# A change to a kernel

A Trainium2 kernel in raw Bass. Each change is traced through the code before it is run; then its result is given, and at the end why.

## The inputs

From the reference program:

~~~python
kernel_name = 'mk_flamingo_gated_d1_seqx_r4_d4e787'
~~~

The reference program's inputs, by name, type and shape:

~~~text
x: float32 [4, 512, 512]
ctx_512: float32 [4, 64, 128]
g_xattn: float32 [1]
g_ffn: float32 [1]
L0_xattn_Wq: float32 [512, 512]
L0_xattn_Wkv_expand: float32 [1024, 128]
L0_xattn_Wout: float32 [512, 512]
L0_ffn_gate_w: float32 [8, 512]
L0_ffn_w1: float32 [8, 256, 512]
L0_ffn_w2: float32 [8, 512, 256]
L0_ffn_w3: float32 [8, 256, 512]
L0_ffn_ws1: float32 [256, 512]
L0_ffn_ws2: float32 [512, 256]
L0_ffn_ws3: float32 [256, 512]
~~~

## The kernel

This version passes the check below. Parts that the changes do not touch are left out, as marked.

~~~python
from contextlib import ExitStack
import numpy as np
import concourse.bass as bass
import concourse.mybir as mybir
F32 = mybir.dt.float32
F16 = mybir.dt.float16
I32 = mybir.dt.int32
ALU = mybir.AluOpType
ACT = mybir.ActivationFunctionType
AX = mybir.AxisListType
PE_ENGINE = mybir.EngineType.PE
SP_ENGINE = mybir.EngineType.SP
# ... lines 13 to 15 left out
SK, L = 64, 128
NH, HD = 16, 32
E, INTER = 8, 256
TOK = B * SQ
NT = TOK // P
PER = SQ // P
# ... lines 22 to 31 left out
BLOCKS = LIST // P
# ... lines 33 to 48 left out
def block_program(nc, x, ctx_rows, gates, wq, wkv, wout, gate_w, experts, out):
    with ExitStack() as stack:
# ... lines 51 to 73 left out
        S = part(PER * NH * SK)
# ... lines 75 to 136 left out
        earlier = sb("earlier", [P, P], F16)
# ... lines 138 to 163 left out
        bank = [stack.enter_context(nc.psum_tensor(f"bank{n}", [P, 512], F32)) for n in range(8)]
        score_bank, turn_bank, mm_bank = bank[0:2], bank[2:4], bank[4:8]
# ... lines 166 to 193 left out
        own_step, sent_step, spot_step, row_hot, hots, sends, ld_listed, got0_hi, got0_step, lists_mm, got_ready = (
            sem(n) for n in ("own_step", "sent_step", "spot_step", "row_hot", "hots", "sends", "ld_listed", "got0_hi", "got0_step",
                             "lists_mm", "got_ready"))
# ... lines 197 to 199 left out
        z_mm, base_ready = sem("z_mm"), sem("base_ready")
# ... lines 201 to 267 left out
        def down_bank(f, i):
            if f < B - 2:
                return mm_bank[2 + i % 2]
            return (score_bank[1], mm_bank[2], mm_bank[3], mm_bank[2])[i] if f == B - 2 else mm_bank[3 - i % 2]
        def out_bank(b, i):
            return mm_bank[ATTEND_LAST[i] if isinstance(b, int) and b == B - 1 else i]
# ... lines 274 to 418 left out
        def _(pool):
# ... lines 420 to 427 left out
            pool.affine_select(out=ident[:, :], in_=ident[:, :], compare_op=ALU.not_equal, fill=1.0,
                               base=0, pattern=[[-1, P]], channel_multiplier=1).then_inc(consts, 1)
            pool.affine_select(out=earlier[:, :], in_=earlier[:, :], compare_op=ALU.is_gt, fill=0.0,
                               base=0, pattern=[[1, P]], channel_multiplier=-1).then_inc(consts, 1)
            pool.memset(kbd.bitcast(F32), 0.0).then_inc(consts, 1)
            pool.iota(first_high[:, :], pattern=[[-1, E]], base=E, channel_multiplier=0,
                      allow_small_or_imprecise_dtypes=True).then_inc(consts, 1)
            pool.iota(list_at[:, :], pattern=[[LIST, E]], base=0, channel_multiplier=0,
                      allow_small_or_imprecise_dtypes=True).then_inc(consts, 1)
            pool.iota(seen[:, :], pattern=[[LIST, E]], base=0, channel_multiplier=0,
                      allow_small_or_imprecise_dtypes=True).then_inc(consts, 1)
            pool.affine_select(out=before_e[:, :], in_=before_e[:, :], compare_op=ALU.is_ge, fill=0.0,
                               base=-BLOCKS, pattern=[[-BLOCKS, E]], channel_multiplier=1).then_inc(consts, 1)
            pool.affine_select(out=upto_e[:, :], in_=upto_e[:, :], compare_op=ALU.is_ge, fill=0.0,
                               base=0, pattern=[[-BLOCKS, E]], channel_multiplier=1).then_inc(consts, 1)
            pool.affine_select(out=not_last[:, :], in_=not_last[:, :], compare_op=ALU.is_gt, fill=0.0,
                               base=(E - 1) * BLOCKS, pattern=[[0, 1]], channel_multiplier=-1).then_inc(consts, 1)
            for n in range(2):
                pool.iota(pair[:, n, :, :, 0], pattern=[[P, PER], [0, 2]], base=(n - 2) * SQ - TOK,
                          channel_multiplier=1).then_inc(consts, 1)
            pool.iota(token[:, :], pattern=[[P, PER]], base=(B - 1) * SQ - TOK, channel_multiplier=1,
                      allow_small_or_imprecise_dtypes=True).then_inc(consts, 1)
            pool.iota(along[:, :], pattern=[[1, P]], base=0, channel_multiplier=0,
                      allow_small_or_imprecise_dtypes=True).then_inc(consts, 1)
            pool.iota(down_no[:, :], pattern=[[0, 1]], base=0, channel_multiplier=1,
                      allow_small_or_imprecise_dtypes=True).then_inc(consts, 1)
            pool.iota(spare_at[:, :], pattern=[[P, TILES]], base=0, channel_multiplier=1,
                      allow_small_or_imprecise_dtypes=True).then_inc(consts, 1)
            pool.iota(tile_no[:, :], pattern=[[1, TILES]], base=0, channel_multiplier=0,
# ... lines 457 to 479 left out
            def softmax_mask(b):
# ... lines 481 to 483 left out
                pool.affine_select(out=sv, in_=sv, compare_op=ALU.is_ge, fill=FILL, base=0,
# ... lines 485 to 586 left out
        def _(act):
            def hi(dst, src, scale=1.0):
                return nc.scalar.activation(dst, src, ACT.Copy, scale=scale)
            def fill_k(b):
                for n in range(GH):
                    rows = slice(n * HD, (n + 1) * HD)
                    last = hi(kbdv[rows, :, :, n % 2 * SK:(n % 2 + 1) * SK],
                              kc[rows, :, :, bass.ds(b, 1), :].rearrange("p h g b k -> p h g (b k)"))
                    last.then_inc(k_filled, 1)
# ... lines 596 to 615 left out
            def values_hi(b):
                act.wait_ge(v_mm, b + 1)
                hi(vc[:, 0, b, :], mm_bank[b][:, :], S_KV / (S_CTX * S_W)).then_inc(v_hi, 1)
# ... lines 619 to 631 left out
            def tanh_h(b, i):
                act.wait_ge(h_mm, 4 * b + i + 1)
                nc.scalar.activation(th[:, i % 2, :], mm_bank[i % 2][:, 0:INTER], ACT.Tanh,
# ... lines 635 to 668 left out
            def send_lists(g0, g1):
                act.wait_ge(sent_step, 3)
                for g in range(g0, g1):
# ... lines 672 to 711 left out
            def last_attention(b, f):
# ... lines 713 to 727 left out
                for n, g in enumerate(ATTEND_LAST):
                    act.wait_ge(a_mm, 4 * b + n + 1)
                    hi(aTv[:, 0, g, :], mm_bank[g][:, :], S_A / (S_P * S_KV)).then_inc(a_hi, 1)
# ... lines 731 to 756 left out
            def iteration(b, prev):
# ... lines 758 to 782 left out
                for g in range(NG):
                    act.wait_ge(a_mm, 4 * b + g + 1)
                    hi(aTv[:, 0, g, :], mm_bank[g][:, :], S_A / (S_P * S_KV)).then_inc(a_hi, 1)
# ... lines 786 to 804 left out
            def project_hi(b, g):
                act.wait_ge(q_mm, 4 * b + g + 1)
                hi(qTv[:, 0, g, :], mm_bank[g][:, :], S_Q / (S_LN * S_W)).then_inc(q_hi, 1)
# ... lines 808 to 898 left out
        def _(dve):
# ... lines 900 to 978 left out
            def values_lo(b):
                dve.wait_ge(v_hi, b + 1)
                lo(vc[:, 1, b, :], mm_bank[b][:, :], vc[:, 0, b, :], S_KV / (S_CTX * S_W)).then_inc(v_lo, 1)
            def turn_lo(b, kind, i):
                number, bank_ = turn_no(b, kind, i)
                dve.wait_ge(turned_hi, number)
                turn_halves(lambda dst, src, scale: lo(dst[1], src, dst[0], scale), kind, i, bank_).then_inc(turned_lo, 1)
# ... lines 986 to 1003 left out
            lg_bank = mm_bank[3][:, 0:PER * E].rearrange("p (i e) -> p i e", i=PER)
# ... lines 1005 to 1062 left out
            def hidden(b, i):
# ... lines 1064 to 1066 left out
                V.scalar_tensor_tensor(out=uu[:, s, :], in0=th[:, s, :], scalar=1.0, in1=mm_bank[s][:, 0:INTER],
                                       op0=ALU.add, op1=ALU.mult).then_inc(u_ready, 1)
                dve.wait_ge(u_ready, t + 1)
                V.scalar_tensor_tensor(out=gg[:, i, :], in0=uu[:, s, :], scalar=0.5 * S_G / (S_LN * S_W) ** 2,
                                       in1=mm_bank[s][:, INTER:2 * INTER], op0=ALU.mult,
                                       op1=ALU.mult).then_inc(g_ready, 1)
            def base(b, i):
                t = 4 * b + i
                dve.wait_ge(z_mm, t + 1)
                V.scalar_tensor_tensor(out=x_tile(t), in0=down_bank(b, i)[:, :], scalar=gl[:, 1:2],
                                       in1=x_tile(t), op0=ALU.mult, op1=ALU.add).then_inc(base_ready, 1)
# ... lines 1078 to 1082 left out
            def after_attention(f):
# ... lines 1084 to 1086 left out
                turn_lo(c, "x2", 1)
                norm2(f, 1)
            def feed_forward(f):
# ... lines 1090 to 1093 left out
                turn_lo(c, "x2", 2)
                hidden(f, 1)
                turn_lo(c, "x2", 3)
                turn_lo(c, "g", 0)
# ... lines 1098 to 1100 left out
                turn_lo(c, "x", 0)
                turn_lo(c, "g", 1)
                router_logits(f)
                base(f, 0)
                router_choose(f, 0)
                turn_lo(c, "x", 1)
                hidden(f, 3)
                turn_lo(c, "g", 2)
                router_choose(f, 1)
                turn_lo(c, "x", 2)
                turn_lo(c, "g", 3)
                base(f, 1)
                turn_lo(c, "x", 3)
                base(f, 2)
                base(f, 3)
            def last_attention(b, f):
# ... lines 1117 to 1119 left out
                turn_lo(b, "x2", 2)
                head_sum(b, 0)
                turn_lo(b, "x2", 3)
# ... lines 1123 to 1125 left out
                turn_lo(b, "g", 0)
# ... lines 1127 to 1132 left out
                for n, g in enumerate(ATTEND_LAST):
                    dve.wait_ge(a_hi, 4 * b + n + 1)
                    lo(aTv[:, 1, g, :], mm_bank[g][:, :], aTv[:, 0, g, :], S_A / (S_P * S_KV)).then_inc(a_lo, 1)
                turn_lo(b, "g", 1)
# ... lines 1137 to 1144 left out
                turn_lo(b + 1, "x2", 0)
                aggregate2(b, 1)
                turn_lo(b + 1, "x2", 1)
# ... lines 1148 to 1156 left out
            def last_place(b):
# ... lines 1158 to 1170 left out
                dve.wait_ge(pos_out, b + 1)
                V.tensor_tensor(tiles_e[:, 0, :], seen[:, :], list_at[:, :], ALU.subtract).then_inc(pick_step, 1)
                for k in range(2):
                    dve.wait_ge(route2_step, chosen - 1 + k)
                    last = step(V.tensor_reduce(last_slot[:, k, :], sel[:, k], AX.X, ALU.add))
                dve.wait_ge(pick_step, 1)
                V.tensor_scalar(tiles_i[:, 0, :], tiles_e[:, 0, :], float(P - 1), float(P), ALU.add,
                                ALU.max).then_inc(pick_step, 1)
                dve.wait_ge(route2_step, last)
                V.tensor_scalar(spot_i[:, 0, :], both(last_slot[:, :, :]), 7, None, ALU.arith_shift_right).then_inc(spot_step, 1)
                V.tensor_scalar(spot_i[:, 1, :], both(last_slot[:, :, :]), P - 1, None, ALU.bitwise_and).then_inc(spot_step, 1)
                dve.wait_ge(pick_step, 2)
                V.tensor_scalar(tiles_i[:, 1, :], tiles_i[:, 0, :], 7, None, ALU.arith_shift_right).then_inc(pick_step, 1)
                dve.wait_ge(spot_step, 2)
                V.tensor_copy(spot[:, :, :], spot_i[:, :, :]).then_inc(spot_step, 1)
                dve.wait_ge(pick_step, 3)
                V.tensor_copy(tiles_e[:, 1, :], tiles_i[:, 1, :]).then_inc(pick_step, 1)
            def rows_hot():
                dve.wait_ge(spot_step, 3)
                dve.wait_ge(img_lo, PARTS * len(IMAGE))
                for g in range(2 * PER):
                    V.tensor_scalar(in_row[:, g, :], along16[:, :], spot[:, 1, g:g + 1], None,
                                    ALU.is_equal).then_inc(row_hot, 1)
            def blocks_hot():
                for g in range(2 * PER):
                    V.tensor_scalar(send[:, 0, g, :], along16[:, :], spot[:, 1, g:g + 1], token[:, g % PER:g % PER + 1],
                                    ALU.is_equal, ALU.mult).then_inc(hots, 1)
                    V.tensor_scalar(in_block[:, g, :], along16[:, :], spot[:, 0, g:g + 1], None,
                                    ALU.is_equal).then_inc(hots, 1)
            def pick_tiles():
                dve.wait_ge(pick_step, 4)
                V.tensor_tensor(tiles_e[:, 2, :], tiles_e[:, 1, :], before_e[:, :], ALU.mult).then_inc(pick_step, 1)
                V.tensor_tensor(tiles_e[:, 3, :], tiles_e[:, 1, :], upto_e[:, :], ALU.mult).then_inc(pick_step, 1)
                dve.wait_ge(pick_step, 6)
                V.tensor_reduce(starts[:, 0:2], tiles_e[:, 2:4, :], AX.X, ALU.add).then_inc(pick_step, 1)
                dve.wait_ge(pick_step, 7)
                V.tensor_tensor(starts[:, 2:3], starts[:, 0:1], own[:, 1:2], ALU.add).then_inc(pick_step, 1)
                V.tensor_scalar(past[:, :], tile_no[:, :], starts[:, 1:2], 1.0 / BLOCKS, ALU.is_ge,
                                ALU.mult).then_inc(pick_ready, 1)
                V.scalar_tensor_tensor(out=order16[:, :], in0=starts[:, 1:2], scalar=not_last[:, :], in1=starts[:, 0:1],
                                       op0=ALU.mult, op1=ALU.subtract).then_inc(pick_ready, 1)
                dve.wait_ge(pick_step, 8)
                V.tensor_scalar(pick[:, :], tile_no[:, :], starts[:, 2:3], None, ALU.is_equal).then_inc(pick_ready, 1)
            def listed_before():
                dve.wait_ge(ld_listed, 16)
                V.tensor_copy(got0[:, 0, :], listed[:, :, 0]).then_inc(got0_step, 1)
                dve.wait_ge(got0_hi, 1)
                V.scalar_tensor_tensor(out=got0[:, 2, :], in0=listed[:, :, 1].bitcast(F32), scalar=S_SEND,
                                       in1=got0[:, 1, :], op0=ALU.mult, op1=ALU.subtract).then_inc(got0_step, 1)
            def add_lists():
                dve.wait_ge(got0_step, 2)
                dve.wait_ge(lists_mm, 1)
                V.tensor_tensor(got[:, :, :], score_bank[1][:, 0:3 * P].rearrange("p (v r) -> p v r", v=3), got0[:, :, :],
                                ALU.add).then_inc(got_ready, 1)
            def column(v):
                return score_bank[0][:, v * TILES:(v + 1) * TILES]
            def read_entries():
                dve.wait_ge(entry_mm, 1)
                V.tensor_scalar(entry[:, 0, :], column(0), float(TOK), None, ALU.add).then_inc(entry_ready, 1)
            def read_table():
                V.tensor_copy(tab[0:1, 0, :], score_bank[0][0:1, 3 * TILES:4 * TILES]).then_inc(table_ready, 1)
                V.tensor_scalar(tab[0:1, 1, :], score_bank[0][0:1, 4 * TILES:5 * TILES], 1.0, None,
                                ALU.add).then_inc(table_ready, 1)
            def read_weights():
                V.tensor_copy(found[:, 0, :], column(2)).then_inc(entry_step, 1)
                V.scalar_tensor_tensor(out=found[:, 1, :], in0=column(0), scalar=0.0, in1=spare_at[:, :],
                                       op0=ALU.is_ge, op1=ALU.mult).then_inc(entry_step, 1)
                dve.wait_ge(entry_step, 1)
                V.scalar_tensor_tensor(out=found[:, 2, :], in0=column(1), scalar=1.0, in1=found[:, 0, :],
                                       op0=ALU.mult, op1=ALU.add).then_inc(entry_step, 1)
                dve.wait_ge(entry_step, 2)
                V.scalar_tensor_tensor(out=entry[:, 1, :], in0=column(0), scalar=float(TOK), in1=found[:, 1, :],
                                       op0=ALU.add, op1=ALU.add).then_inc(weight_ready, 1)
                dve.wait_ge(entry_step, 3)
                V.tensor_scalar(weight[:, :], found[:, 2, :], gl[:, 1:2], 1.0 / S_SEND, ALU.mult,
                                ALU.mult).then_inc(weight_ready, 1)
            def last_feed_forward(f):
                c = f + 1
                norm2(f, 1)
                base(f - 1, 0)
# ... lines 1251 to 1258 stand in the diff
                last_place(f)
                hidden(f, 1)
                rows_hot()
# ... lines 1262 to 1273 stand in the diff
                base(f - 1, 3)
                read_weights()
                turn_lo(c, "g", 2)
                hidden(f, 3)
                base(f, 0)
                turn_lo(c, "g", 3)
                base(f, 1)
            def shared_lo_half(h):
                at = E * WE + h * (HALF // 2)
                dve.wait_ge(shared_hi, h + 1)
                lo(arena16[:, at + HALF:at + HALF + HALF // 2], shared_raw[h],
                   arena16[:, at:at + HALF // 2], S_W).then_inc(shared_lo, 1)
            def probabilities_lo(b, i):
                turn_lo(b, "p", 2 * i)
                turn_lo(b, "p", 2 * i + 1)
            def project_lo(b, g):
                dve.wait_ge(q_hi, 4 * b + g + 1)
                lo(qTv[:, 1, g, :], mm_bank[g][:, :], qTv[:, 0, g, :], S_Q / (S_LN * S_W)).then_inc(q_lo, 1)
            def iteration(b, prev):
                if prev is None:
                    head_max(b, 3)
                    head_sum(b, 0)
                else:
                    feed_forward(prev)
                    router_place(prev)
                    head_sum(b, 2)
                for kind, n in mix(b):
                    if kind == "q":
                        project_lo(b + 1, n)
                        if prev is None and n < 2:
                            head_sum(b, n + 1)
                    elif kind == "v":
                        values_lo(n)
                        if n == 0:
                            head_sum(b, 3)
                    else:
                        probabilities_lo(b, n)
                        if prev is not None and n == 0:
                            head_sum(b, 3)
                        if prev is None:
                            statistics1(((11, 12), (13,), (14,), (15,))[n])
                if prev is None:
                    aggregate1(3)
                for g in range(NG):
                    dve.wait_ge(a_hi, 4 * b + g + 1)
                    lo(aTv[:, 1, g, :], mm_bank[g][:, :], aTv[:, 0, g, :], S_A / (S_P * S_KV)).then_inc(a_lo, 1)
                if prev is None:
                    shared_lo_half(0)
                    shared_lo_half(1)
                    dve.wait_ge(gate_hi, 1)
                    lo(gate_s[:, 1].rearrange("p c e -> p (c e)"), gate_raw[:, :],
                       gate_s[:, 0].rearrange("p c e -> p (c e)"), S_W).then_inc(gate_lo, 1)
                head_max(b + 1, 0)
                x1_and_statistics(b, 0)
                if prev is None:
                    bias1(3)
                head_max(b + 1, 1)
                x1_and_statistics(b, 1)
                aggregate2(b, 0)
                norm2(b, 0)
                x1_and_statistics(b, 2)
                turn_lo(b + 1, "x2", 0)
                head_max(b + 1, 2)
                make_x1(b, 3)
            turn_lo(None, "x", 0)
            turn_lo(None, "x", 1)
            wq_low(0)
            turn_lo(None, "x", 2)
            turn_lo(None, "x", 3)
            wq_low(1)
            dve.wait_ge(ld_x1, 16)
            statistics1(range(PER, PER + 2))
            context_lo()
            project_lo(0, 0)
            statistics1(range(PER + 2, 2 * PER))
            aggregate1(2)
            project_lo(0, 1)
            bias1(2)
            keys_lo()
            dve.wait_ge(wout_hi, 1)
# ... lines 1354 to 1362 left out
            turn_lo(0, "x", 0)
            turn_lo(0, "x", 1)
            statistics1(range(10, 11))
            turn_lo(0, "x", 2)
            turn_lo(0, "x", 3)
# ... lines 1368 to 1399 left out
            base(B - 1, 2)
# ... lines 1401 to 1404 left out
            base(B - 1, 3)
# ... lines 1406 to 1410 left out
                    step(it, s)
            for s in range(RING):
                step(ROUNDS - 1, s, turn=s == 0, nxt=s < 2)
        @block.tensor
        def _(pe):
            def product(dst, pairs):
                steps = [(a(u), b(v)) for a, b in pairs for u, v in ((0, 0), (0, 1), (1, 0))]
                for n, (a, b) in enumerate(steps):
                    last = nc.tensor.matmul(dst, a, b, start=n == 0, stop=n == len(steps) - 1)
                return last
            def turn(dst, src, n):
                for c in range(n):
                    last = nc.tensor.transpose(dst[:, c * P:(c + 1) * P], src[:, c * P:(c + 1) * P], ident[:, :])
                return last
            def keys():
                pe.wait_ge(kv_lo, 2)
                for g in range(NG):
                    product(keys_bank(g).rearrange("p (b k) -> p b k", b=B),
                            [(lambda h, g=g: wkv_s[:, h, g * P:(g + 1) * P],
                              lambda h: ctx_s[:, h, :, 0, :])]).then_inc(k_mm, 1)
            def values(b):
                pe.wait_ge(q_lo, NG + b + 1)
                product(mm_bank[b][:, :],
                        [(lambda h, b=b: ctx_s[:, h, b].rearrange("p e k -> p (e k)"),
                          lambda h: wkv_s[:, h, D:2 * D])]).then_inc(v_mm, 1)
            def router(i0, i1):
                for i in range(i0, i1):
                    cols = mm_bank[3][:, i * E:(i + 1) * E]
                    last = product(cols, [(lambda h, c=c, i=i: x2T[:, h, c, i * P:(i + 1) * P],
                                           lambda h, c=c: gate_s[:, h, c, :]) for c in range(DC)])
                return last
            def shared_w(h, c):
                at = E * WE + h * HALF + c * D
                return arena16[:, at:at + D]
            def turn_tile(b, kind, i):
                number, bank_ = turn_no(b, kind, i)
                if turn_after(b, kind, i) > 0:
                    pe.wait_ge(turned_lo, turn_after(b, kind, i))
                elif b is not None:
                    pe.wait_ge(s_copied, 2 * NT)
                src = {"x": xn1, "x2": xn2, "p": S, "g": gg[:, i % PER, :]}[kind]
                n = IC if kind == "g" else DC
                if kind != "g":
                    src = src[:, i * D:(i + 1) * D]
                turn(bank_, src, n).then_inc(turned, 1)
            def split_done(b, kind, i):
                pe.wait_ge(turned_lo, turn_no(b, kind, i)[0])
            def hidden(f, i):
                split_done(f + 1, "x2", i)
                if i >= 2:
                    pe.wait_ge(g_ready, 4 * f + i - 1)
                product(mm_bank[i % 2][:, :], [(lambda h, c=c: x2T[:, h, c, i * P:(i + 1) * P],
                                                lambda h, c=c: shared_w(h, c)) for c in range(DC)]).then_inc(h_mm, 1)
            def turn_g(f, i):
                pe.wait_ge(g_ready, 4 * f + i + 1)
                turn_tile(f + 1, "g", i)
            def down(f, i):
                split_done(f + 1, "g", i)
                if f < B - 2:
                    if i == 1:
                        pe.wait_ge(lg_out, f + 1)
                    if i >= 2:
                        pe.wait_ge(base_ready, 4 * f + i - 1)
                elif (f, i) == (B - 2, 2):
                    pe.wait_ge(lg_out, B)
                elif f == B - 1 or i == 3:
                    pe.wait_ge(base_ready, 4 * f + i - 1)
                product(down_bank(f, i)[:, :], [(lambda h, c=c: gT[:, i, h, c, :],
                                                    lambda h, c=c: shared_w(h, DC + c))
                                                   for c in range(IC)]).then_inc(z_mm, 1)
            def count_pairs(f):
                pe.wait_ge(mask_ready, f + 1)
                if not isinstance(f, int) or f < B - 1:
                    pe.wait_ge(s_copied, 8 * f + 16)
                dst = score_bank[0]
                nc.tensor.matmul(dst[:, 0:PER * E], earlier[:, :], mask16[:, :], start=True, stop=False)
                for i in range(1, PER):
                    nc.tensor.matmul(dst[:, i * E:PER * E], ones16[:, :], mask16[:, 0:(PER - i) * E],
                                     start=False, stop=i == PER - 1)
                for i in range(PER):
# ... lines 1491 to 1504 stand in the diff
                pe.wait_ge(pick_ready, 3)
                nc.tensor.matmul(score_bank[0][0:1, column(3)], ones16[:, 0:1], past[:, :], start=True, stop=True)
                nc.tensor.matmul(score_bank[0][0:1, column(4)], order16[:, :], past[:, :], start=True, stop=True)
                pe.wait_ge(got_ready, 1)
                for v in range(3):
                    last = nc.tensor.matmul(score_bank[0][:, column(v)], got[:, v, :], pick[:, :],
                                            start=True, stop=True)
                last.then_inc(entry_mm, 1)
            def turn_x(b, i):
                pe.wait_ge(xn1_ready, (0 if b is None else 4 * b + 4) + i + 1)
                turn_tile(b, "x", i)
            def turn_x2(f, i):
                pe.wait_ge(xn2_ready, 4 * f + i + 1)
                turn_tile(f + 1, "x2", i)
            def scores(b, i):
                if not (isinstance(b, int) and b == 0 and i == 0):
                    pe.wait_ge(s_copied, 2 * (4 * b + i))
                for g in range(NG):
                    for n, (u, v) in enumerate(((0, 0), (0, 1), (1, 0))):
                        for half in range(2):
                            at = slice(half * P // 2, (half + 1) * P // 2)
                            ins = nc.tensor.matmul(score_bank[half][:, g * P:(g + 1) * P],
                                                   qTv[at, u, g, i * P:(i + 1) * P], kbdv[at, v, g, :],
                                                   start=n == 0, stop=n == 2)
                            if g == NG - 1 and n == 2:
                                ins.then_inc(s_mm, 1)
            def attend(b, g):
                for n, (u, v) in enumerate(((0, 0), (0, 1), (1, 0))):
                    for j in range(GH):
                        keys_at = slice(j % 2 * SK, (j % 2 + 1) * SK)
                        head = (g * GH + j) * HD
                        last = nc.tensor.matmul(mm_bank[g][j * HD:(j + 1) * HD, :],
                                                vc[keys_at, u, b, head:head + HD], PTv[keys_at, v, pair_of(g, j), :],
                                                start=n == 0, stop=n == 2)
                return last
            def project_out(b, i, order):
                for n, g in enumerate(order):
                    if i == 0:
                        pe.wait_ge(a_lo, 4 * b + n + 1)
                    for u, v in ((0, 0), (0, 1), (1, 0)):
                        last = nc.tensor.matmul(out_bank(b, i)[:, :], aTv[:, u, g, i * P:(i + 1) * P], woutv[:, v, g, :],
                                                start=n == 0 and u + v == 0, stop=n == NG - 1 and u == 1)
                last.then_inc(y_mm, 1)
            def project(b, g):
                product(mm_bank[g][:, :], [(lambda h, c=c: wqv[:, h, g, c, :],
                                            lambda h, c=c: xTv[:, h, c, :]) for c in range(DC)]).then_inc(q_mm, 1)
            def turn_probabilities(b, i):
                pe.wait_ge(p_ready, 4 * b + i + 1)
                turn_tile(b, "p", 2 * i)
                turn_tile(b, "p", 2 * i + 1)
            def feed_forward(f):
                c = f + 1
                turn_x2(f, 1)
                hidden(f, 0)
                scores(c, 3)
                turn_x2(f, 2)
                hidden(f, 1)
                turn_x2(f, 3)
                turn_g(f, 0)
                router(0, 2)
                hidden(f, 2)
                split_done(c, "x2", 3)
                router(2, 4).then_inc(lg_mm, 1)
                turn_x(c, 0)
                turn_g(f, 1)
                down(f, 0)
                hidden(f, 3)
                turn_x(c, 1)
                turn_g(f, 2)
                down(f, 1)
                turn_x(c, 2)
                turn_g(f, 3)
                down(f, 2)
                turn_x(c, 3)
                count_pairs(f)
                down(f, 3)
            def last_attention(b, f):
                turn_x2(f, 1)
                hidden(f, 0)
                scores(b, 3)
                turn_x2(f, 2)
                hidden(f, 1)
                turn_x2(f, 3)
                turn_g(f, 0)
                router(0, 2)
                hidden(f, 2)
                split_done(b, "x2", 3)
                router(2, 4).then_inc(lg_mm, 1)
                turn_probabilities(b, 0)
                hidden(f, 3)
                for i in range(1, PER):
                    turn_probabilities(b, i)
                keep_clock(2, mm_bank[2])
                split_done(b, "p", 2 * PER - 1)
                for g in ATTEND_LAST:
                    if g == 3:
                        pe.wait_ge(lg_out, f + 1)
                    if g < 2:
                        pe.wait_ge(g_ready, 4 * f + 3 + g)
                    attend(b, g).then_inc(a_mm, 1)
                turn_g(f, 1)
                for i in range(PER):
                    project_out(b, i, ATTEND_LAST)
                count_pairs(f)
                turn_x2(b, 0)
                turn_x2(b, 1)
            def last_feed_forward(f):
                c = f + 1
                down(f - 1, 0)
                hidden(f, 0)
                turn_x2(f, 2)
                turn_x2(f, 3)
                router(0, 2)
                turn_g(f - 1, 2)
                turn_g(f - 1, 3)
                down(f - 1, 1)
                split_done(c, "x2", 3)
                router(2, 4).then_inc(lg_mm, 1)
                hidden(f, 1)
                down(f - 1, 2)
                count_pairs(f)
# ... lines 1626 to 1635 stand in the diff
                turn_g(f, 3)
            def iteration(b, prev):
                if prev is None:
                    scores(b, 3)
                else:
                    feed_forward(prev)
                for kind, n in mix(b):
                    if kind == "q":
                        if n == 0:
                            split_done(b, "x", 3)
                        if prev is None:
                            pe.wait_ge(q_lo, n + 1)
                        elif n >= 2:
                            pe.wait_ge(base_ready, 4 * b + n - 3)
                        project(b + 1, n)
                    elif kind == "v":
                        values(n)
                    else:
                        turn_probabilities(b, n)
                split_done(b, "p", 2 * PER - 1)
                pe.wait_ge(v_lo, b + 1)
                for g in range(NG):
                    if prev is None:
                        pe.wait_ge(v_lo, g + 1)
                    else:
                        pe.wait_ge(q_lo, 4 * (b + 1) + g + 1)
                    attend(b, g).then_inc(a_mm, 1)
                pe.wait_ge(q_lo, 4 * (b + 2))
                pe.wait_ge(k_filled, GH * (b + 2))
                if prev is not None:
                    pe.wait_ge(pos_out, b)
                scores(b + 1, 0)
                if prev is None:
                    pe.wait_ge(wout_lo, 1)
                for i in range(PER):
                    project_out(b, i, range(NG))
                    if i < 2:
                        scores(b + 1, i + 1)
                    if i == 2:
                        if prev is None:
                            keep_clock(8, turn_bank[0])
                        turn_x2(b, 0)
            def keep_clock(n, dst):
                for _ in range(n):
                    nc.tensor.matmul(dst[:, 0:P], ident[:, :], ident[:, :], start=True, stop=True)
            pe.wait_ge(consts, 9)
            keep_clock(14, mm_bank[3])
            pe.wait_ge(ln1_power, 1)
            keep_clock(2, mm_bank[3])
            for i in range(PER):
                turn_x(None, i)
                if i > 0:
                    keep_clock(2, mm_bank[3])
            pe.wait_ge(wq_lo, 1)
            keep_clock(4, mm_bank[3])
            split_done(None, "x", 3)
            project(0, 0)
            project(0, 1)
            keys()
            pe.wait_ge(wq_lo, 2)
            project(0, 2)
            project(0, 3)
            pe.wait_ge(k_lo, NG)
            turn_x(0, 0)
            turn_x(0, 1)
            pe.wait_ge(q_lo, 1)
            keep_clock(5, mm_bank[0])
            pe.wait_ge(q_lo, 4)
            pe.wait_ge(k_filled, GH)
            scores(0, 0)
            turn_x(0, 2)
            turn_x(0, 3)
            scores(0, 1)
            keep_clock(4, mm_bank[0])
            scores(0, 2)
            keep_clock(4, mm_bank[0])
            iteration(0, None)
            pe.wait_ge(gate_lo, 1)
            pe.wait_ge(shared_lo, 2)
            for b in range(1, B - 1):
# ... lines 1716 to 1769 left out
            down(B - 1, 2)
            turn_rows(1, 1, 0)
            hidden_e(0, 0, e)
            down(B - 1, 3)
# ... lines 1774 to 1810 left out
~~~

## The check

Each version is built for the chip and then run in the instruction-level simulator with its race detector on. The run must end, and the outputs must be finite and agree with the reference within bounds. A version can fail by a data race, a semaphore race, a deadlock, NaN or inf, wrong values, a read of memory that it has not written, or a refusal by the build. The simulator fills memory that was never written with NaN and refuses most reads of bytes that still belong to an earlier tile.

## Change 1, to the kernel above

~~~diff
--- before.py
+++ after.py
@@ -1251,8 +1251,10 @@
                 hidden(f, 0)
                 turn_lo(c, "x2", 2)
                 turn_lo(c, "x2", 3)
+                turn_lo(f, "g", 2)
+                turn_lo(f, "g", 3)
+                base(f - 1, 1)
                 router_logits(f)
-                turn_lo(f, "g", 2)
                 router_choose(f, 0)
                 router_choose(f, 1)
                 sent_weights()
@@ -1262,12 +1264,10 @@
                 blocks_hot()
                 pick_tiles()
                 listed_before()
-                turn_lo(f, "g", 3)
                 add_lists()
                 turn_lo(c, "g", 0)
                 read_entries()
                 read_table()
-                base(f - 1, 1)
                 base(f - 1, 2)
                 hidden(f, 2)
                 turn_lo(c, "g", 1)
@@ -1491,14 +1491,15 @@
                     last = nc.tensor.matmul(dst[:, PER * E:PER * E + E], ones16[:, :], mask16[:, i * E:(i + 1) * E],
                                             start=i == 0, stop=i == PER - 1)
                 last.then_inc(pos_mm, 1)
-            def place_lists():
+            def place_lists(g0, g1):
                 pe.wait_ge(base_ready, 4 * (B - 2) + 1)
-                for g in range(2 * PER):
+                for g in range(g0, g1):
                     pe.wait_ge(hots, 2 * g + 2)
                     pe.wait_ge(sends, 2 * g + 2)
                     last = nc.tensor.matmul(score_bank[1][:, 0:3 * P].rearrange("p (v r) -> p v r", v=3),
                                             in_block[:, g, :], send[:, :, g, :], start=g == 0, stop=g == 2 * PER - 1)
-                last.then_inc(lists_mm, 1)
+                if g1 == 2 * PER:
+                    last.then_inc(lists_mm, 1)
             def find_entries():
                 def column(v):
                     return slice(v * TILES, (v + 1) * TILES)
@@ -1626,10 +1627,12 @@
                 hidden(f, 2)
                 turn_g(f, 0)
                 hidden(f, 3)
-                place_lists()
+                place_lists(0, PER)
+                down(f - 1, 3)
+                place_lists(PER, 2 * PER)
+                find_entries()
                 turn_g(f, 1)
-                find_entries()
-                down(f - 1, 3)
+                keep_clock(3, mm_bank[3])
                 down(f, 0)
                 turn_g(f, 2)
                 down(f, 1)
~~~

### Trace

1. Hunks in order.
 - DVE `last_feed_forward`: `turn_lo(f,"g",2)`, `turn_lo(f,"g",3)` and `base(f-1,1)` move ahead of `router_logits(f)` (turn banks, `turned_lo`, mm_bank[2], `base_ready`).
 - DVE: the old sites of `turn_lo(f,"g",3)` and `base(f-1,1)` go.
 - PE `place_lists(g0, g1)`: the loop is split; `lists_mm` rises only when g1 == 8 (score_bank[1]).
 - PE `last_feed_forward`: lists 0..3, `down(f-1,3)`, lists 4..7, `find_entries()`, `turn_g(f,1)`, a new `keep_clock(3, mm_bank[3])`, then `down(f,0)`.

2. Moved turns. Does the DVE now wait for something the PE issues later? The PE order is `router(0,2)`, `turn_g(f-1,2)`, `turn_g(f-1,3)`, `down(f-1,1)`, `router(2,4)`. Both transposes precede `lg_mm`, so on the PE side the earlier place is served. The sequence of `turn_lo` calls among themselves stays x2 2, x2 3, g 2, g 3, then c's g 0, so the `turned_lo` numbering holds. `turn_lo` also waits for `turned_hi` from the scalar engine, whose order here is left out; a cycle through it cannot be shown or excluded from the printed lines.

3. Moved `base(f-1,1)`, f = B-1. It waits `z_mm` at 4(B-2)+2, supplied by `down(f-1,1)`, which sits before `router(2,4)`. That product's `split_done` on c's predecessor g 1 was met in the preceding phase, where `turn_lo(b,"g",1)` is printed. Its bank is `mm_bank[2]`, while the router uses mm_bank[3]; no cycle appears. The increments of `base_ready` keep the order base 0, 1, 2, 3, so each count still names the same tile.

4. Split `place_lists`. First half: g = 0, 1, 2, 3 with `hots` 2, 4, 6, 8; `start` only at g = 0. Second half: g = 4..7 with `hots` 10..16; `stop` at g = 7. Could `down(f-1,3)` in between clear the open group's bits? By the Trainium skill's PSUM page a starting matmul clears only its own bank and quadrants; `down_bank(B-2,3)` is mm_bank[2], the lists are in score_bank[1]. The group survives. `lists_mm` rises once, after g = 7, as `dve.wait_ge(lists_mm, 1)` needs.

5. `down(f-1,3)` early. It waits `split_done` for g 3 (now early on the DVE) and `base_ready` >= 4(B-2)+2, which means base(f-1,1) has read mm_bank[2]. Both come before `blocks_hot` on the DVE, so this overwrite is guarded.

6. `find_entries` before `turn_g(f,1)`. It waits `pick_ready` 3 and `got_ready` 1, from `pick_tiles` and `add_lists`; `add_lists` needs only the lists and `got0_step`. The DVE then reaches `turn_lo(c,"g",0)`, whose `turn_g(f,0)` was issued earlier. Nothing on the printed lines loops.

7. `keep_clock(3, mm_bank[3])` performs `nc.tensor.matmul(dst[:, 0:P], ident, ident, start=True, stop=True)` three times, with no wait of its own. Who still owns mm_bank[3]? `down_bank(B-2, 2)` is mm_bank[3], so `down(f-1,2)` left its product there. Its reader is DVE `base(f-1,2)`: `in0=down_bank(b, i)[:, :]`, all 512 columns. The next legitimate writer, `down(f,0)` (mm_bank[3]), waits `base_ready` >= 4(B-1)-1 = 4(B-2)+3, exactly that read, but this wait stands after the new matmuls.

8. Does an earlier PE wait cover it? On the DVE the read comes after `add_lists`, `turn_lo(c,"g",0)`, `read_entries`, `read_table`. `turn_tile` also waits `turned_lo` at an unprinted number, yet the first `turn_lo` after `base(f-1,2)` is c's g 1, which needs this very transpose; a wait that high could never be met. So no wait orders the write after the read.

9. Timing makes it concrete: `read_entries` waits `entry_mm`, the last matmul of `find_entries`. From there the PE runs four transposes' worth or fewer and the clock matmuls, while the DVE runs `read_entries`, two table reads and then base 2. The identity product may replace columns 0..127 before they are read, and the two engines may meet in one bank, which the Trainium skill's PSUM page names as a collision.

10. Weighing: the mm_bank[3] write against the `base(f-1,2)` read is unordered on every schedule, so the race detector should meet it; wrong values would follow from the same fault. A scalar-engine cycle from step 2 is merely possible. The forecast is a data race.

Verdict before the run: it fails with a data race (chance of passing: 4 in 100).

### Result

The version failed with a data race.

~~~text
PsumBankConflict: PSUM bank conflict (core 0): DVE READ(bank7) and the earlier PE WRITE(bank7) both use PSUM bank 7, partitions 0-31, and nothing orders them: the earlier instruction is PE instruction #1821 and engine DVE is only synchronized with PE instructions through #1816.
Prior Instruction I-5121 :  PE Matmult out=[dt.float32@bank7_set:[[512, 128], [1, 128]]] in=[dt.float32@ident_set:[[128, 128], [1, 128]], dt.float32@ident_set:[[128, 128], [1, 128]]] start_tensor_calc=True stop_tensor_calc=True tile_size=(128, 128) tile_position=(0, 0) 
Current Instruction I-2791 : DVE TensorScalarPtr wait:S[z_mm]>=11 out=[dt.float32@x_sb_set+5120:[[8192, 128], [1, 512]]] in=[dt.float32@bank7_set:[[512, 128], [1, 512]], dt.float32@gl_set+1:[[4, 128], [1, 1]], dt.float32@x_sb_set+5120:[[8192, 128], [1, 512]]] op0=AluOpType.mult reverse0=False op1=AluOpType.add reverse1=False apply_transpose=False is_tensor_scalar_addr=False is_scalar_tensor_tensor=True is_tensor_tensor_scan=False negate_second_output=False  update:S[base_ready]++1
~~~

## Trying a fix

Steps 7 and 8 found it. PE #1821 is a matmul of `keep_clock(3, mm_bank[3])`, and bank7 is `mm_bank[3]`. With z_mm>=11, the DVE read is `base(B - 2, 2)`. After `got_ready`, `score_bank[1]` is free until a later PE product, so the clock matmuls need no further wait there.

~~~diff
--- before.py
+++ after.py
@@ -1633,5 +1633,5 @@
                 find_entries()
                 turn_g(f, 1)
-                keep_clock(3, mm_bank[3])
+                keep_clock(3, score_bank[1])
                 down(f, 0)
                 turn_g(f, 2)
~~~

The clock matmuls leave bank 7 alone. In `score_bank[1]` they follow `find_entries`, whose `got_ready` wait comes after the read in `add_lists`, so both the order and the lists are safe. `down(f, 0)` keeps its own `base_ready` wait. No semaphore count changes. The risks are a left-out reader of the lists in `score_bank[1]`, and a later fault from the moved turns that the race hid. Both look small. Chance of passing: 88 in 100.

The patched version passed the check.

The run confirms that moving the three clock matmuls to `score_bank[1]` clears the race, and that the moved turns and the split lists pass beside it; the patched version was not run on a chip. The patch cures the fault without a new wait and gives up no part of the change. That the bank stays free "until a later PE product" rested on a guess at left-out lines, which the check did not contradict.

## Why change 1 failed

The deciding rule comes from the message: two engines may not use one PSUM bank and the same partitions with nothing ordering them. Before the change, the next PE write to that bank after `down(f - 1, 2)` was `down(f, 0)`, whose own `base_ready` wait protected the read.

A chip could be harmed too (not run): the product can be overwritten before it is read, and the Trainium skill's PSUM page says that a simultaneous write and read of a bank and quadrant raises `PSUM_COLLISION` and mostly returns wrong data.

The trace in hindsight. The forecast was right. Steps 7 and 8 decided it, and they hold: one found the bank's owner and placed the guarding wait after the new matmuls, the other showed that the nearest PE waits before them do not cover the read.

Step 2 left the scalar engine's order open because its lines are left out. The patched version keeps the moved `turn_lo` and `base` calls and passes, so no deadlock arises there in the simulator. The same pass agrees with steps 3 to 6, including the split lists group around `down(f-1,3)`. Step 8 met an unprinted `turned_lo` number and bounded it by noting that c's g 1 needs this very transpose. The overwriting of columns in step 9 was not seen in output values: the checker reported the missing order.

To carry over. When filler matmuls that carry no wait are added to a PE stream, find the last product left in their target bank and check that every reader of it on another engine is ordered before them, by a direct wait or through a chain of waits, and not only before the bank's next real product.
